# A change to a kernel

A Trainium2 kernel in raw Bass. Each change is traced through the code before it is run; then its result is given, and at the end why.

## The inputs

The reference program's inputs, by name, type and shape:

~~~text
r_dense_proj: float32 [2048, 128]
ids: int32 [2048, 26]
tbl_0: float32 [125000, 128]
tbl_1: float32 [1250, 128]
tbl_2: float32 [12500, 128]
tbl_3: float32 [1000, 128]
tbl_4: float32 [1250, 128]
tbl_5: float32 [12500, 128]
tbl_6: float32 [12500, 128]
tbl_7: float32 [12500, 128]
tbl_8: float32 [1000, 128]
tbl_9: float32 [1250, 128]
tbl_10: float32 [1000, 128]
tbl_11: float32 [12500, 128]
tbl_12: float32 [1000, 128]
tbl_13: float32 [1250, 128]
tbl_14: float32 [1000, 128]
tbl_15: float32 [1000, 128]
tbl_16: float32 [1250, 128]
tbl_17: float32 [12500, 128]
tbl_18: float32 [1250, 128]
tbl_19: float32 [12500, 128]
tbl_20: float32 [1250, 128]
tbl_21: float32 [1000, 128]
tbl_22: float32 [12500, 128]
tbl_23: float32 [1250, 128]
tbl_24: float32 [1250, 128]
tbl_25: float32 [1250, 128]
W_top1: float32 [607, 512]
b_top1: float32 [512]
W_top2: float32 [512, 256]
b_top2: float32 [256]
W_top3: float32 [256, 1]
~~~

## The kernel

This version passes the check below.

~~~python
from contextlib import ExitStack
import concourse.bass as bass
from concourse import mybir
F32 = mybir.dt.float32
F32R = mybir.dt.float32r
I32 = mybir.dt.int32
ACT = mybir.ActivationFunctionType
ALU = mybir.AluOpType
P = 128
BATCH, D = 2048, 128
NT = 26
NV = NT + 1
NM = NV - 1
NS = 32
HOT = (3, 8, 10, 12, 14, 15, 21)
COLD = tuple(t for t in range(NT) if t not in HOT)
ROWS_HOT = 1000
KT = 8
KP = ROWS_HOT // KT
NH, NC = len(HOT), len(COLD)
TILES = 2
CHUNK = TILES * P
CHUNKS = BATCH // CHUNK
GB = 4
TB = -(-NC // GB)
J = 4
GROUPS = CHUNK // J
GT = GROUPS // TILES
GG = 4
STEPS = GT // GG
GM = (J - 1) * NS + NV
HALF = KT // 2
HALVES = 2 * NH
H1, H2 = 512, 256
M1, M2 = H1 // P, H2 // P
NPAIR = NV * (NV - 1) // 2
TURNS = (NV - 1) // 2
ODD = [(n, m) for m in range(1, NV, 2) for n in range(m)]
EVEN = [(n, m) for m in range(2, NV, 2) for n in range(m)]
UP = 64
REST_ODD, REST_EVEN = len(ODD) - P, len(EVEN) - P
K3 = UP + REST_EVEN
ZW = P + K3
ZK = 3
ZROWS = (P, P, K3, P)
TRI = (range(0, 4), range(4, 7), range(7, 10), range(10, 13))
SLOTS = (0,) + tuple(1 + t for t in HOT) + tuple(1 + t for t in COLD)
TURN_AT = {STEPS - TB - 1 + b: b for b in range(TB)}
HOT_AT = {s: h for h, s in enumerate(s for s in range(2 * STEPS) if s % 8)}
MLP_ITEMS = [("z", 0), ("z", 1), ("h1", 0), ("h1", 1), ("h1", 2), ("h1", 3), ("h2", 0), ("h2", 1), ("y", 0)]
MLP_AT = dict(zip((1, 2, 4, 5, 7, 8, 10, 11, 13), MLP_ITEMS))
DENSE_AT = 14
W_ITEMS = 6
W_AT = dict(zip((1, 3, 5, 8, 10, 12), range(W_ITEMS)))
MLP_BANK = {item: n % 2 for n, item in enumerate(MLP_ITEMS)}
def w1_row(pair):
    a, b = sorted((SLOTS[pair[0]], SLOTS[pair[1]]))
    return D + a * NV - a * (a + 1) // 2 + b - a - 1
def zt_blocks(i):
    low, high = i * i, i * (i + 1)
    out = [(0, 0, 2 * i + 1, low)]
    here = min(max(P - high, 0), 2 * i + 2)
    if here:
        out.append((1, 0, here, high))
    if here < 2 * i + 2:
        out.append((1, here, 2 * i + 2, high + here + UP))
    return out
def dlrm_kernel(nc, idx, ids_rows, dense_t, hot_tables, cold_tables, w1_pairs, w1_dense, b1, w2, b2, w3, out):
    ctx = ExitStack()
    with ctx:
        def sb(name, shape, dt=F32):
            return ctx.enter_context(nc.sbuf_tensor(name, shape, dt))
        def sem(name):
            return ctx.enter_context(nc.semaphore(name))
        ident = sb("ident", [P, P])
        ones = sb("ones", [P, 1])
        row_no_i = sb("row_no_i", [P, KT], I32)
        row_no = sb("row_no", [P, KT])
        idx_sb = sb("idx_sb", [P, 2, TILES, NC], I32)
        ids_b = sb("ids_b", [P, 2, CHUNK], I32)
        tab_hi = sb("tab_hi", [P, NH, KT, D], F32R)
        tab_lo = sb("tab_lo", [P, NH, KT, D], F32R)
        onehot = sb("onehot", [P, 2, HALF, CHUNK], F32R)
        rows = sb("rows", [P, TILES, NC, D])
        X = sb("X", [P, 2, TILES * P * NS])
        G = sb("G", [P, NM, GROUPS])
        Zt = sb("Zt", [P, J, ZW])
        dense_x = sb("dense_x", [P, CHUNK])
        z_hi = sb("z_hi", [P, ZK + 1, CHUNK], F32R)
        z_lo = sb("z_lo", [P, ZK + 1, CHUNK], F32R)
        w1_hi = sb("w1_hi", [P, ZK + 1, H1], F32R)
        w1_lo = sb("w1_lo", [P, ZK + 1, H1], F32R)
        w2_hi = sb("w2_hi", [P, M1, H2], F32R)
        w2_lo = sb("w2_lo", [P, M1, H2], F32R)
        w3_sb = sb("w3_sb", [P, M2])
        b1_sb = sb("b1_sb", [P, M1])
        b2_sb = sb("b2_sb", [P, M2])
        h1_f = sb("h1_f", [P, 2, CHUNK])
        h1_hi = sb("h1_hi", [P, M1, CHUNK], F32R)
        h1_lo = sb("h1_lo", [P, M1, CHUNK], F32R)
        h2 = sb("h2", [P, M2, CHUNK])
        hw = sb("hw", [P, CHUNK])
        y_all = sb("y_all", [P, CHUNKS * TILES])
        y_sb = sb("y_sb", [CHUNKS * TILES, P])
        hot_raw = X[:, 1, 0:NH * KT * D].rearrange("p (q n) -> p q n", q=NH)
        ids_first_x = X[:, 1, NH * KT * D:(NH + 1) * KT * D].bitcast(I32).rearrange("p (q s) -> p q s", s=CHUNK)
        ids_first_g = G[:, :, :].rearrange("p m g -> p (m g)")[:, 0:(NH - 4) * CHUNK].bitcast(I32).rearrange(
            "p (q s) -> p q s", s=CHUNK)
        h1_stage = h1_f[:, :, :].rearrange("p k s -> p (k s)")
        h2_stage = h2[:, :, :].rearrange("p k s -> p (k s)")
        zt_stage = Zt[:, :, :].rearrange("p j z -> p (j z)")[:, 0:H1]
        w_raw = (h1_stage, zt_stage, h1_stage, h2_stage, zt_stage, h1_stage)
        def w_place(w1_part, w2_part, item):
            if item <= ZK:
                return w1_part[:, (ZK, 0, 1, 2)[item], :]
            k = 2 * (item - ZK - 1)
            return w2_part[:, k:k + 2, :].rearrange("p k n -> p (k n)")
        ps_ids = ctx.enter_context(nc.psum_tensor("ps_ids", [P, 2, CHUNK], F32))
        ps_hot = ctx.enter_context(nc.psum_tensor("ps_hot", [P, 512], F32))
        ps_xt = ctx.enter_context(nc.psum_tensor("ps_xt", [P, 2, 512], F32))
        ps_g = ctx.enter_context(nc.psum_tensor("ps_g", [P, 2, 512], F32))
        ps_m = ctx.enter_context(nc.psum_tensor("ps_m", [P, 2, 512], F32))
        idx_loaded = [[sem(f"idx_loaded_{x}_{t}") for t in range(TILES)] for x in range(2)]
        gathered = [[sem(f"gathered_{t}_{b}") for b in range(TB)] for t in range(TILES)]
        slots_free = sem("slots_free")
        ids_first_loaded = [sem(f"ids_first_loaded_{h}") for h in range(3)]
        ids_loaded = [sem(f"ids_loaded_{h}") for h in range(2)]
        ids_used = sem("ids_used")
        hot_loaded = [sem(f"hot_loaded_{q}") for q in range(NH)]
        w_loaded = [sem(f"w_loaded_{i}") for i in range(W_ITEMS)]
        small_loaded = sem("small_loaded")
        dense_x_loaded = sem("dense_x_loaded")
        ident_zero = sem("ident_zero")
        ident_ready = sem("ident_ready")
        ones_ready = sem("ones_ready")
        blanks_ready = sem("blanks_ready")
        iota_ready = sem("iota_ready")
        row_no_ready = sem("row_no_ready")
        hot_hi_ready = sem("hot_hi_ready")
        hot_ready = sem("hot_ready")
        wd_ready = sem("wd_ready")
        w_hi_ready = sem("w_hi_ready")
        w_ready = sem("w_ready")
        onehot_ready = sem("onehot_ready")
        onehot_used = sem("onehot_used")
        hot_in_x = sem("hot_in_x")
        dense_in_x = sem("dense_in_x")
        xt_done = sem("xt_done")
        xt_in_x = sem("xt_in_x")
        gram_done = sem("gram_done")
        gram_in_g = sem("gram_in_g")
        tri_done = sem("tri_done")
        zt_dve = sem("zt_dve")
        zt_act = sem("zt_act")
        z_done = sem("z_done")
        z_hi_ready = sem("z_hi_ready")
        zd_hi_ready = sem("zd_hi_ready")
        z_ready = sem("z_ready")
        zd_ready = sem("zd_ready")
        h1_done = sem("h1_done")
        h1_f_ready = sem("h1_f_ready")
        h1_hi_ready = sem("h1_hi_ready")
        h1_ready = sem("h1_ready")
        h2_done = sem("h2_done")
        h2_ready = sem("h2_ready")
        hw_first = sem("hw_first")
        hw_ready = sem("hw_ready")
        y_done = sem("y_done")
        y_ready = sem("y_ready")
        y_turned = sem("y_turned")
        y_sb_ready = sem("y_sb_ready")
        stored = sem("stored")
        block = ctx.enter_context(nc.Block())
        def all_chunks(eng, chunk):
            chunk(0, 0, 0)
            with eng.Fori(0, CHUNKS // 2 - 1) as i:
                chunk(2 * i + 1, 1, i)
                chunk(2 * i + 2, 0, i + 1)
            chunk(CHUNKS - 1, 1, CHUNKS // 2 - 1)
        def is_first(c):
            return isinstance(c, int) and c == 0
        def is_last(c):
            return isinstance(c, int) and c == CHUNKS - 1
        def ids_slot(x, n, q):
            before = NH * x + q
            return before % 2, NH * n + before // 2 + 1
        def dense_of(x):
            return X[:, x, :].rearrange("p (g j n) -> p j g n", j=J, n=NS)[:, :, :, 0]
        def split_samples(a):
            return a.rearrange("p (j g) -> p j g", j=J)
        def x_tile(x, t):
            return X[:, x, t * P * NS:(t + 1) * P * NS].rearrange("p (s n) -> p s n", n=NS)
        def tri_bank(i):
            return (ps_m[:, 1, :], ps_m[:, 0, :], ps_xt[:, 1, :], ps_xt[:, 0, :])[i]
        def pack_triangle(copy, i):
            for o, turn in enumerate(TRI[i]):
                for upper, n0, n1, col in zt_blocks(turn):
                    half = slice(UP * upper, UP * upper + GROUPS)
                    last = copy(Zt[half, :, col:col + n1 - n0],
                                tri_bank(i)[half, o * P:(o + 1) * P]
                                .rearrange("p (j n) -> p j n", j=J)[:, :, n0:n1])
            return last
        def z_parts(i, z):
            ps = ps_m[:, MLP_BANK["z", i], :].rearrange("p (j u g) -> p u j g", j=J, u=2)
            zz = z[:, :, :].rearrange("p k (j g) -> p k j g", j=J)
            if i == 0:
                return [(zz[:, 0:2, :, :], ps)]
            return [(zz[0:REST_ODD, 2, :, :], ps[0:REST_ODD, 0, :, :]), (zz[UP:K3, 2, :, :], ps[UP:K3, 1, :, :])]
        def load_w(eng, item):
            if item == 0:
                eng.dma_start(h1_stage, w1_dense[0:P, :]).then_inc(w_loaded[item], 16)
                eng.dma_start(h2_stage, w1_dense[P:2 * P, :]).then_inc(w_loaded[item], 16)
            elif item <= ZK:
                eng.dma_start(w_raw[item], w1_pairs[(item - 1) * P:item * P, :]).then_inc(w_loaded[item], 16)
            else:
                k = 2 * (item - ZK - 1)
                eng.dma_start(w_raw[item].rearrange("p (k n) -> p k n", k=2),
                              w2[k * P:(k + 2) * P, :].rearrange("(k p) n -> p k n", p=P)
                              ).then_inc(w_loaded[item], 16)
        @block.sync
        def _(sp):
            def load_idx(c, x):
                for t in range(TILES):
                    sp.dma_start(idx_sb[:, x, t, :], idx[:, bass.ds(TILES * c + t, 1), :].rearrange("p o q -> p (o q)")
                                 ).then_inc(idx_loaded[x][t], 16)
            def load_dense(c):
                sp.dma_start(dense_x[:, :], dense_t[:, bass.ds(c * CHUNK, CHUNK)]).then_inc(dense_x_loaded, 16)
            load_idx(0, 0)
            for part, (dst, q0, q1) in enumerate(((ids_first_x[0:KP, 0:1, :], 0, 1), (ids_first_x[0:KP, 1:4, :], 1, 4),
                                                  (ids_first_g[0:KP, :, :], 4, NH))):
                sp.dma_start(dst, ids_rows[0:1, q0:q1, :].broadcast_to([KP, q1 - q0, CHUNK])
                             ).then_inc(ids_first_loaded[part], 16)
            load_dense(0)
            sp.wait_ge(hot_loaded[NH - 1], 16)
            load_w(sp, 0)
            load_w(sp, 1)
            sp.dma_start(w3_sb[:, :], w3.rearrange("(k p) o -> p (k o)", p=P), allow_slow_non_contiguous=True
                         ).then_inc(small_loaded, 16)
            sp.dma_start(b1_sb[:, :], b1.rearrange("(k p) -> p k", p=P), allow_slow_non_contiguous=True
                         ).then_inc(small_loaded, 16)
            sp.dma_start(b2_sb[:, :], b2.rearrange("(k p) -> p k", p=P), allow_slow_non_contiguous=True
                         ).then_inc(small_loaded, 16)
            def chunk(c, x, n):
                if not is_last(c):
                    for q in range(NH):
                        if not (is_first(c) and q < 2):
                            sp.wait_ge(ids_used, NH * c + q - 1)
                        slot, _ = ids_slot(x, n, q)
                        sp.dma_start(ids_b[0:KP, slot:slot + 1, :],
                                     ids_rows[bass.ds(c + 1, 1), q:q + 1, :].broadcast_to([KP, 1, CHUNK])
                                     ).then_inc(ids_loaded[slot], 16)
                        if q == 1:
                            if not is_first(c):
                                sp.wait_ge(xt_done, TB * TILES * c)
                            load_idx(c + 1, 1 - x)
                            sp.wait_ge(dense_in_x, TILES * (c + 1))
                            load_dense(c + 1)
            all_chunks(sp, chunk)
            sp.wait_ge(y_sb_ready, 1)
            sp.dma_start(out.rearrange("(k p) o -> k (p o)", p=P), y_sb[:, :]).then_inc(stored, 16)
            sp.wait_ge(stored, 16)
        @block.gpsimd
        def _(pool):
            pool.iota(row_no_i[:, :], pattern=[[1, KT]], base=0, channel_multiplier=KT).then_inc(iota_ready, 1)
            pool.memset(ident[:, :], 0.0).then_inc(ident_zero, 1)
            pool.wait_ge(ident_zero, 1)
            pool.affine_select(out=ident[:, :], in_=ident[:, :], compare_op=ALU.not_equal, fill=1.0,
                               base=0, pattern=[[-1, P]], channel_multiplier=1).then_inc(ident_ready, 1)
            def chunk(c, x, n):
                for t in range(TILES):
                    for q in range(NC):
                        wait = q % GB == 0 and not is_first(c)
                        if wait:
                            pool.wait_ge(xt_done, TB * (TILES * (c - 1) + t) + q // GB + 1)
                        if q == 0:
                            pool.wait_ge(idx_loaded[x][t], 16 * (n + 1))
                        if wait:
                            pool.sem_inc(slots_free, 1)
                        pool.indirect_dma_start(rows[:, t, q, :], None, cold_tables[q],
                                                bass.IndirectOffsetOnAxis(ap=idx_sb[:, x, t, q:q + 1], axis=0)
                                                ).then_inc(gathered[t][q // GB], 16)
            all_chunks(pool, chunk)
        @block.tensor
        def _(pe):
            def hot_step(c, half):
                q, part = half // 2, half % 2
                pe.wait_ge(onehot_ready, HALVES * c + half + 1)
                if part == 0 and not (is_first(c) and q == 0):
                    pe.wait_ge(hot_in_x, NH * c + q)
                for w in (tab_hi, tab_lo):
                    if is_first(c) and part == 0:
                        pe.wait_ge(hot_hi_ready if w is tab_hi else hot_ready, q + 1)
                    for k in range(HALF):
                        last = nc.tensor.matmul(ps_hot[:, 0:CHUNK], w[0:KP, q, part * HALF + k, :],
                                                onehot[0:KP, part, k, :],
                                                start=(part == 0 and k == 0 and w is tab_hi),
                                                stop=(part == 1 and k == HALF - 1 and w is tab_lo))
                last.then_inc(onehot_used, 1)
            def turn_step(c, t, b):
                tables = range(GB * b, min(GB * (b + 1), NC))
                pe.wait_ge(gathered[t][b], 16 * len(tables) * (c + 1))
                if not (is_first(c) and TB * t + b < 2):
                    pe.wait_ge(xt_in_x, TB * (TILES * c + t) + b - 1)
                for i, q in enumerate(tables):
                    last = nc.tensor.transpose(ps_xt[:, (TB * t + b) % 2, i * P:(i + 1) * P],
                                               rows[:, t, q, :], ident[:, :])
                last.then_inc(xt_done, 1)
            def gram_step(c, x, t, b):
                k = TILES * c + t
                if b == 0:
                    pe.wait_ge(hot_in_x, NH * (c + 1))
                    pe.wait_ge(dense_in_x, TILES * (c + 1))
                    pe.wait_ge(xt_in_x, TB * (k + 1))
                if not (is_first(c) and t == 0 and b < 2):
                    pe.wait_ge(gram_in_g, STEPS * k + b - 1)
                for i in range(GG):
                    s0 = (GG * b + i) * J
                    four = x_tile(x, t)[:, s0:s0 + J, :]
                    last = nc.tensor.matmul(ps_g[0:GM, b % 2, i * J * NM:(i + 1) * J * NM],
                                            four.rearrange("p j n -> p (j n)")[:, 0:GM], four[:, :, 1:NV],
                                            start=True, stop=True)
                last.then_inc(gram_done, 1)
            def triangle(c):
                pe.wait_ge(gram_in_g, STEPS * TILES * (c + 1))
                for i, turns in enumerate(TRI):
                    if i < 2 and not is_first(c):
                        pe.wait_ge((h2_ready, y_ready)[i], (M2, 1)[i] * c)
                    elif i >= 2:
                        pe.wait_ge(xt_in_x, TB * (TILES * (c + 1) + (not is_last(c))) + i - 3)
                    for o, turn in enumerate(turns):
                        two = G[0:GM, 2 * turn:2 * turn + 2, :].rearrange("p m g -> p (m g)")
                        last = nc.tensor.transpose(tri_bank(i)[:, o * P:o * P + GM], two, ident[0:GM, 0:GM])
                    last.then_inc(tri_done, 1)
            def three_passes(acc, w_hi, w_lo, x_hi, x_lo, start, stop):
                nc.tensor.matmul(acc, w_hi, x_hi, start=start, stop=False)
                nc.tensor.matmul(acc, w_hi, x_lo, start=False, stop=False)
                return nc.tensor.matmul(acc, w_lo, x_hi, start=False, stop=stop)
            def mlp_item(u, what, i):
                bank = MLP_BANK[what, i]
                acc = ps_m[:, bank, 0:CHUNK]
                cols = slice(i * P, (i + 1) * P)
                if what == "z":
                    pe.wait_ge(zt_dve, 2 * (u + 1))
                    pe.wait_ge(zt_act, 2 * (u + 1))
                    width = (P, K3)[i]
                    for j in range(J):
                        last = nc.tensor.transpose(ps_m[0:width, bank, j * P:(j + 1) * P],
                                                   Zt[:, j, P * i:P * i + width], ident[:, :])
                    last.then_inc(z_done, 1)
                elif what == "h1":
                    if i == 0:
                        pe.wait_ge(zd_ready, u + 1)
                        pe.wait_ge(z_ready, 2 * u + 1)
                    if i >= 2:
                        pe.wait_ge(h1_f_ready, M1 * u + i - 1)
                    for k in (ZK, 0, 1, 2):
                        r = ZROWS[k]
                        if i == 0 and k == 2:
                            pe.wait_ge(z_ready, 2 * u + 2)
                        last = three_passes(acc, w1_hi[0:r, k, cols], w1_lo[0:r, k, cols], z_hi[0:r, k, :],
                                            z_lo[0:r, k, :], k == ZK, k == ZK - 1)
                    last.then_inc(h1_done, 1)
                elif what == "h2":
                    for k in range(M1):
                        if i == 0 and k in (0, M1 - 1):
                            pe.wait_ge(h1_ready, M1 * u + max(k, M1 - 2) + 1)
                        last = three_passes(acc, w2_hi[:, k, cols], w2_lo[:, k, cols], h1_hi[:, k, :],
                                            h1_lo[:, k, :], k == 0, k == M1 - 1)
                    last.then_inc(h2_done, 1)
                else:
                    pe.wait_ge(hw_ready, u + 1)
                    for h in range(TILES):
                        last = nc.tensor.matmul(ps_m[:, bank, h:h + 1], hw[:, h * P:(h + 1) * P], ones[:, :],
                                                start=True, stop=True)
                    last.then_inc(y_done, 1)
            def chunk(c, x, n):
                for s in range(TILES * STEPS):
                    t, b = divmod(s, STEPS)
                    gram_step(c, x, t, b)
                    if b in TURN_AT:
                        if t < TILES - 1:
                            turn_step(c, t + 1, TURN_AT[b])
                        elif not is_last(c):
                            turn_step(c + 1, 0, TURN_AT[b])
                    if s in HOT_AT and not is_last(c):
                        hot_step(c + 1, HOT_AT[s])
                    if s in MLP_AT and not is_first(c):
                        mlp_item(c - 1, *MLP_AT[s])
                triangle(c)
                if is_first(c):
                    pe.wait_ge(w_ready, W_ITEMS)
                    pe.wait_ge(ones_ready, 1)
                    pe.wait_ge(blanks_ready, 5)
            for q in range(NH):
                hot_step(0, 2 * q)
                hot_step(0, 2 * q + 1)
                if q == NH - TB:
                    pe.wait_ge(ident_ready, 1)
                if q >= NH - TB:
                    turn_step(0, 0, q - (NH - TB))
            pe.wait_ge(blanks_ready, 3)
            all_chunks(pe, chunk)
            for item in MLP_ITEMS:
                mlp_item(CHUNKS - 1, *item)
            pe.wait_ge(y_ready, CHUNKS)
            nc.tensor.transpose(ps_m[0:CHUNKS * TILES, 1, 0:P], y_all[:, :], ident[:, :]).then_inc(y_turned, 1)
        @block.scalar
        def _(act):
            def hot_evac(c, x, q, body=None):
                act.wait_ge(onehot_used, HALVES * c + 2 * q + 2)
                if q == 0:
                    act.wait_ge(dense_x_loaded, 16 * (c + 1))
                    if body is not None and not is_first(body):
                        act.wait_ge(zd_ready, body)
                    for t in range(TILES):
                        nc.scalar.copy(x_tile(x, t)[:, :, 0].rearrange("p (g j) -> p g j", j=J),
                                       dense_x[:, :].rearrange("p (j g) -> p g j", j=J)[:, GT * t:GT * (t + 1), :]
                                       ).then_inc(dense_in_x, 1)
                nc.scalar.copy(X[:, x, :].rearrange("p (s n) -> p s n", n=NS)[:, :, 1 + q],
                               ps_hot[:, 0:CHUNK]).then_inc(hot_in_x, 1)
            def turn_evac(c, x, t, b):
                act.wait_ge(xt_done, TB * (TILES * c + t) + b + 1)
                n0, n = 1 + NH + GB * b, min(GB, NC - GB * b)
                nc.scalar.copy(x_tile(x, t)[:, :, n0:n0 + n],
                               ps_xt[:, (TB * t + b) % 2, 0:n * P].rearrange("p (n s) -> p s n", n=n)
                               ).then_inc(xt_in_x, 1)
            def gram_evac(c, t, b):
                act.wait_ge(gram_done, STEPS * (TILES * c + t) + b + 1)
                g0 = GT * t + GG * b
                for j in range(J):
                    rows_j = slice(NS * j, min(NS * (j + 1), GM))
                    last = nc.scalar.copy(
                        G[rows_j, :, g0:g0 + GG],
                        ps_g[rows_j, b % 2, 0:GG * J * NM]
                        .rearrange("p (i m) -> p m i", i=GG)[:, NM * j:NM * (j + 1), :])
                last.then_inc(gram_in_g, 1)
            def mlp_item(u, what, i):
                bank = MLP_BANK[what, i]
                if what == "z":
                    act.wait_ge(z_done, 2 * u + i + 1)
                    for dst, src in z_parts(i, z_hi):
                        last = nc.scalar.copy(dst, src)
                    last.then_inc(z_hi_ready, 1)
                elif what == "h1":
                    act.wait_ge(h1_done, M1 * u + i + 1)
                    if i >= 2:
                        act.wait_ge(h1_ready, M1 * u + i - 1)
                    nc.scalar.activation(h1_f[:, i % 2, :], ps_m[:, bank, 0:CHUNK], ACT.Relu,
                                         bias=b1_sb[:, i:i + 1]).then_inc(h1_f_ready, 1)
                    act.wait_ge(h1_f_ready, M1 * u + i + 1)
                    nc.scalar.copy(h1_hi[:, i, :], h1_f[:, i % 2, :]).then_inc(h1_hi_ready, 1)
                elif what == "h2":
                    act.wait_ge(h2_done, M2 * u + i + 1)
                    nc.scalar.activation(h2[:, i, :], ps_m[:, bank, 0:CHUNK], ACT.Relu,
                                         bias=b2_sb[:, i:i + 1]).then_inc(h2_ready, 1)
            def w_item(i):
                if i == 0:
                    act.wait_ge(wd_ready, 1)
                else:
                    act.wait_ge(w_loaded[i], 16)
                nc.scalar.copy(w_place(w1_hi, w2_hi, i), w_raw[i]).then_inc(w_hi_ready, 1)
                if i in (1, 2, 3):
                    act.wait_ge(w_ready, i)
                    for later in ((2, 3), (4,), (5,))[i - 1]:
                        load_w(act, later)
            def dense_to_z(c, x):
                if not is_first(c):
                    act.wait_ge(h1_done, M1 * c)
                nc.scalar.copy(split_samples(z_hi[:, ZK, :]), dense_of(x)).then_inc(zd_hi_ready, 1)
            def chunk(c, x, n):
                if not is_first(c):
                    act.wait_ge(tri_done, len(TRI) * c)
                for s in range(TILES * STEPS):
                    t, b = divmod(s, STEPS)
                    gram_evac(c, t, b)
                    if b in TURN_AT:
                        if t < TILES - 1:
                            turn_evac(c, x, t + 1, TURN_AT[b])
                        elif not is_last(c):
                            turn_evac(c + 1, 1 - x, 0, TURN_AT[b])
                    if s in HOT_AT and HOT_AT[s] % 2 == 1 and not is_last(c):
                        hot_evac(c + 1, 1 - x, HOT_AT[s] // 2, c)
                    if s in W_AT and is_first(c):
                        w_item(W_AT[s])
                    if s in MLP_AT and not is_first(c):
                        mlp_item(c - 1, *MLP_AT[s])
                    if s == DENSE_AT:
                        dense_to_z(c, x)
                if is_first(c):
                    act.wait_ge(blanks_ready, 5)
                for i in (1, 3):
                    act.wait_ge(tri_done, len(TRI) * c + i + 1)
                    pack_triangle(nc.scalar.copy, i).then_inc(zt_act, 1)
            act.wait_ge(iota_ready, 1)
            nc.scalar.copy(row_no[:, :], row_no_i[:, :]).then_inc(row_no_ready, 1)
            for q in range(NH):
                act.dma_start(hot_raw[0:KP, q, :], hot_tables[q].rearrange("(p k) d -> p (k d)", k=KT)
                              ).then_inc(hot_loaded[q], 16)
            def hot_hi(q):
                act.wait_ge(hot_loaded[q], 16)
                nc.scalar.copy(tab_hi[0:KP, q, :, :].rearrange("p k d -> p (k d)"), hot_raw[0:KP, q, :]
                               ).then_inc(hot_hi_ready, 1)
            hot_hi(0)
            hot_hi(1)
            for q in range(NH):
                if q + 2 < NH:
                    hot_hi(q + 2)
                hot_evac(0, 0, q)
                if q >= NH - TB:
                    turn_evac(0, 0, 0, q - (NH - TB))
            act.wait_ge(small_loaded, 48)
            all_chunks(act, chunk)
            for item in MLP_ITEMS:
                mlp_item(CHUNKS - 1, *item)
        @block.vector
        def _(dve):
            def onehot_columns(ids, part):
                for k in range(HALF):
                    kk = part * HALF + k
                    last = nc.vector.tensor_scalar(onehot[0:KP, part, k, :], ids, row_no[0:KP, kk:kk + 1], None,
                                                   ALU.is_equal)
                last.then_inc(onehot_ready, 1)
            def make_onehot(c, x, n, half):
                q, part = half // 2, half % 2
                slot, count = ids_slot(x, n, q)
                if part == 0:
                    dve.wait_ge(ids_loaded[slot], 16 * count)
                    nc.vector.tensor_copy(ps_ids[0:KP, slot, :], ids_b[0:KP, slot, :]).then_inc(ids_used, 1)
                    dve.wait_ge(ids_used, NH * (c - 1) + q + 1)
                dve.wait_ge(onehot_used, HALVES * c + half - 1)
                onehot_columns(ps_ids[0:KP, slot, :], part)
            def mlp_item(u, what, i):
                if what == "z":
                    dve.wait_ge(z_hi_ready, 2 * u + i + 1)
                    for (lo, src), (hi, _) in zip(z_parts(i, z_lo), z_parts(i, z_hi)):
                        last = nc.vector.tensor_tensor(lo, src, hi, ALU.subtract)
                    last.then_inc(z_ready, 1)
                elif what == "h1":
                    dve.wait_ge(h1_hi_ready, M1 * u + i + 1)
                    nc.vector.tensor_tensor(h1_lo[:, i, :], h1_f[:, i % 2, :], h1_hi[:, i, :],
                                            ALU.subtract).then_inc(h1_ready, 1)
                elif what == "h2":
                    dve.wait_ge(h2_ready, M2 * u + i + 1)
                    if i == 0:
                        nc.vector.tensor_scalar(hw[:, :], h2[:, 0, :], w3_sb[:, 0:1], None, ALU.mult
                                                ).then_inc(hw_first, 1)
                    else:
                        dve.wait_ge(hw_first, u + 1)
                        nc.vector.scalar_tensor_tensor(hw[:, :], h2[:, i, :], w3_sb[:, i:i + 1], hw[:, :],
                                                       ALU.mult, ALU.add).then_inc(hw_ready, 1)
                else:
                    dve.wait_ge(y_done, u + 1)
                    nc.vector.tensor_copy(y_all[:, bass.ds(TILES * u, TILES)],
                                          ps_m[:, MLP_BANK["y", 0], 0:TILES]).then_inc(y_ready, 1)
            def w_item(i):
                if i == 0:
                    dve.wait_ge(w_loaded[i], 32)
                    nc.vector.tensor_tensor(w_raw[0], w_raw[0], h2_stage, ALU.add).then_inc(wd_ready, 1)
                    dve.wait_ge(wd_ready, 1)
                dve.wait_ge(w_hi_ready, i + 1)
                nc.vector.tensor_tensor(w_place(w1_lo, w2_lo, i), w_raw[i], w_place(w1_hi, w2_hi, i),
                                        ALU.subtract).then_inc(w_ready, 1)
                if i == W_ITEMS - 1:
                    dve.wait_ge(w_ready, W_ITEMS)
                    nc.vector.memset(Zt[:, :, :], 0.0).then_inc(blanks_ready, 1)
                    dve.wait_ge(blanks_ready, 5)
            def pack(c):
                for i in (0, 2):
                    dve.wait_ge(tri_done, len(TRI) * c + i + 1)
                    pack_triangle(nc.vector.tensor_copy, i).then_inc(zt_dve, 1)
            def chunk(c, x, n):
                if not is_last(c):
                    make_onehot(c + 1, x, n, 0)
                    make_onehot(c + 1, x, n, 1)
                if not is_first(c):
                    pack(c - 1)
                for s in range(TILES * STEPS):
                    if HOT_AT.get(s + 2, 0) >= 2 and not is_last(c):
                        make_onehot(c + 1, x, n, HOT_AT[s + 2])
                    if s in W_AT and is_first(c):
                        w_item(W_AT[s])
                    if s in MLP_AT and not is_first(c):
                        mlp_item(c - 1, *MLP_AT[s])
                    if s == DENSE_AT:
                        dve.wait_ge(zd_hi_ready, c + 1)
                        nc.vector.tensor_tensor(split_samples(z_lo[:, ZK, :]), dense_of(x),
                                                split_samples(z_hi[:, ZK, :]), ALU.subtract).then_inc(zd_ready, 1)
            def clear_blanks(x):
                nc.vector.memset(X[:, x, :].rearrange("p (s n) -> p s n", n=NS)[:, :, NV:NS], 0.0
                                 ).then_inc(blanks_ready, 1)
            nc.vector.memset(ones[:, :], 1.0).then_inc(ones_ready, 1)
            nc.vector.memset(z_hi[0:K3, 2, :].bitcast(F32), 0.0).then_inc(blanks_ready, 1)
            nc.vector.memset(z_lo[0:K3, 2, :].bitcast(F32), 0.0).then_inc(blanks_ready, 1)
            clear_blanks(0)
            dve.wait_ge(row_no_ready, 1)
            def split_table(q):
                dve.wait_ge(hot_hi_ready, q + 1)
                nc.vector.tensor_tensor(tab_lo[0:KP, q, :, :].rearrange("p k d -> p (k d)"), hot_raw[0:KP, q, :],
                                        tab_hi[0:KP, q, :, :].rearrange("p k d -> p (k d)"),
                                        ALU.subtract).then_inc(hot_ready, 1)
            for q in range(NH):
                if q > 0:
                    split_table(q)
                for part in range(2):
                    if q in (0, 1, 4) and part == 0:
                        dve.wait_ge(ids_first_loaded[(0, 1, 4).index(q)], 16)
                    if q > 0:
                        dve.wait_ge(onehot_used, 2 * q + part - 1)
                    onehot_columns((ids_first_x[0:KP, q, :] if q < 4 else ids_first_g[0:KP, q - 4, :]), part)
                if q == 0:
                    split_table(q)
            dve.wait_ge(hot_ready, NH)
            dve.wait_ge(onehot_ready, HALVES)
            clear_blanks(1)
            dve.wait_ge(small_loaded, 48)
            all_chunks(dve, chunk)
            pack(CHUNKS - 1)
            for item in MLP_ITEMS:
                mlp_item(CHUNKS - 1, *item)
            dve.wait_ge(y_turned, 1)
            nc.vector.tensor_copy(y_sb[:, :], ps_m[0:CHUNKS * TILES, 1, 0:P]).then_inc(y_sb_ready, 1)
def kernel(**inputs):
    import numpy as np
    import concourse.bacc as bacc
    from concourse.bass_utils import run_bass_kernel_spmd
    a = {n: np.asarray(v) for n, v in inputs.items()}
    ids = a["ids"].reshape(CHUNKS, J, TILES, GT, NT)
    idx = np.ascontiguousarray(ids[..., list(COLD)].transpose(3, 1, 0, 2, 4)).reshape(P, CHUNKS * TILES, NC)
    ids_rows = np.ascontiguousarray(ids[..., list(HOT)].transpose(0, 4, 2, 3, 1)).reshape(CHUNKS, NH, CHUNK)
    w1 = a["W_top1"]
    w1_pairs = np.zeros((ZK * P, H1), w1.dtype)
    w1_pairs[0:P] = w1[[w1_row(p) for p in ODD[:P]]]
    w1_pairs[P:2 * P] = w1[[w1_row(p) for p in EVEN[:P]]]
    w1_pairs[2 * P:2 * P + REST_ODD] = w1[[w1_row(p) for p in ODD[P:]]]
    w1_pairs[2 * P + UP:2 * P + K3] = w1[[w1_row(p) for p in EVEN[P:]]]
    arrays = {
        "idx": idx,
        "ids_rows": ids_rows,
        "dense_t": np.ascontiguousarray(a["r_dense_proj"].T),
        "w1_pairs": w1_pairs,
        "w1_dense": np.ascontiguousarray(np.concatenate([w1[0:D], w1[D + NPAIR:]])),
        "b1": a["b_top1"], "w2": a["W_top2"], "b2": a["b_top2"], "w3": a["W_top3"],
    }
    for t in HOT + COLD:
        arrays[f"tbl_{t}"] = a[f"tbl_{t}"]
    nc = bacc.Bacc("TRN2", target_bir_lowering=False, num_devices=1)
    ap = {n: nc.dram_tensor(n, v.shape, mybir.dt.from_np(v.dtype), kind="ExternalInput").ap()
          for n, v in arrays.items()}
    out = nc.dram_tensor("out", (BATCH, 1), F32, kind="ExternalOutput").ap()
    dlrm_kernel(nc, ap["idx"], ap["ids_rows"], ap["dense_t"], [ap[f"tbl_{t}"] for t in HOT],
                [ap[f"tbl_{t}"] for t in COLD], ap["w1_pairs"], ap["w1_dense"], ap["b1"], ap["w2"], ap["b2"],
                ap["w3"], out)
    r = run_bass_kernel_spmd(nc, [arrays], core_ids=[0])
    return r.results[0]["out"]
~~~

## The check

Each version is built for the chip and then run in the instruction-level simulator with its race detector on. The run must end, and the outputs must be finite and agree with the reference within bounds. A version can fail by a data race, a semaphore race, a deadlock, NaN or inf, wrong values, a read of memory that it has not written, or a refusal by the build. The simulator fills memory that was never written with NaN and refuses most reads of bytes that still belong to an earlier tile.

## Change 1, to the kernel above

~~~diff
--- before.py
+++ after.py
@@ -14,6 +14,8 @@
 NS = 32
 HOT = (3, 8, 10, 12, 14, 15, 21)
 COLD = tuple(t for t in range(NT) if t not in HOT)
+EARLY = 4
+LATE = len(HOT) - EARLY
 ROWS_HOT = 1000
 KT = 8
 KP = ROWS_HOT // KT
@@ -48,8 +50,8 @@
 TURN_AT = {STEPS - TB - 1 + b: b for b in range(TB)}
 HOT_AT = {s: h for h, s in enumerate(s for s in range(2 * STEPS) if s % 8)}
 MLP_ITEMS = [("z", 0), ("z", 1), ("h1", 0), ("h1", 1), ("h1", 2), ("h1", 3), ("h2", 0), ("h2", 1), ("y", 0)]
-MLP_AT = dict(zip((1, 2, 4, 5, 7, 8, 10, 11, 13), MLP_ITEMS))
-DENSE_AT = 14
+MLP_AT = dict(zip((2, 3, 5, 6, 8, 9, 11, 12, 14), MLP_ITEMS))
+DENSE_AT = 13
 W_ITEMS = 6
 W_AT = dict(zip((1, 3, 5, 8, 10, 12), range(W_ITEMS)))
 MLP_BANK = {item: n % 2 for n, item in enumerate(MLP_ITEMS)}
@@ -65,7 +67,7 @@
     if here < 2 * i + 2:
         out.append((1, here, 2 * i + 2, high + here + UP))
     return out
-def dlrm_kernel(nc, idx, ids_rows, dense_t, hot_tables, cold_tables, w1_pairs, w1_dense, b1, w2, b2, w3, out):
+def dlrm_kernel(nc, idx, idx_late, ids_rows, dense_t, hot_tables, cold_tables, w1_pairs, w1_dense, b1, w2, b2, w3, out):
     ctx = ExitStack()
     with ctx:
         def sb(name, shape, dt=F32):
@@ -77,6 +79,7 @@
         row_no_i = sb("row_no_i", [P, KT], I32)
         row_no = sb("row_no", [P, KT])
         idx_sb = sb("idx_sb", [P, 2, TILES, NC], I32)
+        idx_late_sb = sb("idx_late_sb", [P, TILES, LATE], I32)
         ids_b = sb("ids_b", [P, 2, CHUNK], I32)
         tab_hi = sb("tab_hi", [P, NH, KT, D], F32R)
         tab_lo = sb("tab_lo", [P, NH, KT, D], F32R)
@@ -103,9 +106,9 @@
         y_all = sb("y_all", [P, CHUNKS * TILES])
         y_sb = sb("y_sb", [CHUNKS * TILES, P])
         hot_raw = X[:, 1, 0:NH * KT * D].rearrange("p (q n) -> p q n", q=NH)
-        ids_first_x = X[:, 1, NH * KT * D:(NH + 1) * KT * D].bitcast(I32).rearrange("p (q s) -> p q s", s=CHUNK)
-        ids_first_g = G[:, :, :].rearrange("p m g -> p (m g)")[:, 0:(NH - 4) * CHUNK].bitcast(I32).rearrange(
-            "p (q s) -> p q s", s=CHUNK)
+        ids_first = X[:, 1, NH * KT * D:(NH + 1) * KT * D].bitcast(I32).rearrange("p (q s) -> p q s", q=EARLY)
+        rows_late = (G[:, :, :].rearrange("p m g -> p (m g)")[:, 0:LATE * D],
+                     Zt[:, :, :].rearrange("p j z -> p (j z)")[:, H1:H1 + LATE * D])
         h1_stage = h1_f[:, :, :].rearrange("p k s -> p (k s)")
         h2_stage = h2[:, :, :].rearrange("p k s -> p (k s)")
         zt_stage = Zt[:, :, :].rearrange("p j z -> p (j z)")[:, 0:H1]
@@ -122,6 +125,10 @@
         ps_m = ctx.enter_context(nc.psum_tensor("ps_m", [P, 2, 512], F32))
         idx_loaded = [[sem(f"idx_loaded_{x}_{t}") for t in range(TILES)] for x in range(2)]
         gathered = [[sem(f"gathered_{t}_{b}") for b in range(TB)] for t in range(TILES)]
+        idx_late_loaded = sem("idx_late_loaded")
+        gathered_late = [sem(f"gathered_late_{t}") for t in range(TILES)]
+        late_done = sem("late_done")
+        late_in_x = sem("late_in_x")
         slots_free = sem("slots_free")
         ids_first_loaded = [sem(f"ids_first_loaded_{h}") for h in range(3)]
         ids_loaded = [sem(f"ids_loaded_{h}") for h in range(2)]
@@ -181,6 +188,8 @@
             return isinstance(c, int) and c == 0
         def is_last(c):
             return isinstance(c, int) and c == CHUNKS - 1
+        def onehot_count(c, half):
+            return 1 + (2 * LATE if is_first(c) and half == 2 * EARLY - 1 else 0)
         def ids_slot(x, n, q):
             before = NH * x + q
             return before % 2, NH * n + before // 2 + 1
@@ -226,10 +235,10 @@
             def load_dense(c):
                 sp.dma_start(dense_x[:, :], dense_t[:, bass.ds(c * CHUNK, CHUNK)]).then_inc(dense_x_loaded, 16)
             load_idx(0, 0)
-            for part, (dst, q0, q1) in enumerate(((ids_first_x[0:KP, 0:1, :], 0, 1), (ids_first_x[0:KP, 1:4, :], 1, 4),
-                                                  (ids_first_g[0:KP, :, :], 4, NH))):
-                sp.dma_start(dst, ids_rows[0:1, q0:q1, :].broadcast_to([KP, q1 - q0, CHUNK])
+            for part, (q0, q1) in enumerate(((0, 1), (1, 2), (2, EARLY))):
+                sp.dma_start(ids_first[0:KP, q0:q1, :], ids_rows[0:1, q0:q1, :].broadcast_to([KP, q1 - q0, CHUNK])
                              ).then_inc(ids_first_loaded[part], 16)
+            sp.dma_start(idx_late_sb[:, :, :], idx_late).then_inc(idx_late_loaded, 16)
             load_dense(0)
             sp.wait_ge(hot_loaded[NH - 1], 16)
             load_w(sp, 0)
@@ -279,6 +288,13 @@
                         pool.indirect_dma_start(rows[:, t, q, :], None, cold_tables[q],
                                                 bass.IndirectOffsetOnAxis(ap=idx_sb[:, x, t, q:q + 1], axis=0)
                                                 ).then_inc(gathered[t][q // GB], 16)
+                    if is_first(c):
+                        if t == 0:
+                            pool.wait_ge(idx_late_loaded, 16)
+                        for q in range(LATE):
+                            pool.indirect_dma_start(rows_late[t][:, q * D:(q + 1) * D], None, hot_tables[EARLY + q],
+                                                    bass.IndirectOffsetOnAxis(ap=idx_late_sb[:, t, q:q + 1], axis=0)
+                                                    ).then_inc(gathered_late[t], 16)
             all_chunks(pool, chunk)
         @block.tensor
         def _(pe):
@@ -288,14 +304,14 @@
                 if part == 0 and not (is_first(c) and q == 0):
                     pe.wait_ge(hot_in_x, NH * c + q)
                 for w in (tab_hi, tab_lo):
-                    if is_first(c) and part == 0:
+                    if isinstance(c, int) and c < 2 and part == 0:
                         pe.wait_ge(hot_hi_ready if w is tab_hi else hot_ready, q + 1)
                     for k in range(HALF):
                         last = nc.tensor.matmul(ps_hot[:, 0:CHUNK], w[0:KP, q, part * HALF + k, :],
                                                 onehot[0:KP, part, k, :],
                                                 start=(part == 0 and k == 0 and w is tab_hi),
                                                 stop=(part == 1 and k == HALF - 1 and w is tab_lo))
-                last.then_inc(onehot_used, 1)
+                last.then_inc(onehot_used, onehot_count(c, half))
             def turn_step(c, t, b):
                 tables = range(GB * b, min(GB * (b + 1), NC))
                 pe.wait_ge(gathered[t][b], 16 * len(tables) * (c + 1))
@@ -305,12 +321,20 @@
                     last = nc.tensor.transpose(ps_xt[:, (TB * t + b) % 2, i * P:(i + 1) * P],
                                                rows[:, t, q, :], ident[:, :])
                 last.then_inc(xt_done, 1)
+            def turn_late(t):
+                pe.wait_ge(gathered_late[t], 16 * LATE)
+                for q in range(LATE):
+                    last = nc.tensor.transpose(ps_m[:, t, q * P:(q + 1) * P], rows_late[t][:, q * D:(q + 1) * D],
+                                               ident[:, :])
+                last.then_inc(late_done, 1)
             def gram_step(c, x, t, b):
                 k = TILES * c + t
                 if b == 0:
                     pe.wait_ge(hot_in_x, NH * (c + 1))
                     pe.wait_ge(dense_in_x, TILES * (c + 1))
                     pe.wait_ge(xt_in_x, TB * (k + 1))
+                    if is_first(c):
+                        pe.wait_ge(late_in_x, t + 1)
                 if not (is_first(c) and t == 0 and b < 2):
                     pe.wait_ge(gram_in_g, STEPS * k + b - 1)
                 for i in range(GG):
@@ -380,6 +404,8 @@
                     if b in TURN_AT:
                         if t < TILES - 1:
                             turn_step(c, t + 1, TURN_AT[b])
+                            if is_first(c) and TURN_AT[b] == TB - 1:
+                                turn_late(1)
                         elif not is_last(c):
                             turn_step(c + 1, 0, TURN_AT[b])
                     if s in HOT_AT and not is_last(c):
@@ -391,13 +417,15 @@
                     pe.wait_ge(w_ready, W_ITEMS)
                     pe.wait_ge(ones_ready, 1)
                     pe.wait_ge(blanks_ready, 5)
-            for q in range(NH):
+            for q in range(EARLY):
                 hot_step(0, 2 * q)
                 hot_step(0, 2 * q + 1)
-                if q == NH - TB:
+                if q == EARLY - 2:
                     pe.wait_ge(ident_ready, 1)
-                if q >= NH - TB:
-                    turn_step(0, 0, q - (NH - TB))
+                    turn_step(0, 0, 0)
+            for b in range(1, TB):
+                turn_step(0, 0, b)
+            turn_late(0)
             pe.wait_ge(blanks_ready, 3)
             all_chunks(pe, chunk)
             for item in MLP_ITEMS:
@@ -408,6 +436,9 @@
         def _(act):
             def hot_evac(c, x, q, body=None):
                 act.wait_ge(onehot_used, HALVES * c + 2 * q + 2)
+                if q == 0 and body is not None and is_first(body):
+                    act.wait_ge(hot_ready, NH)
+                    act.wait_ge(onehot_ready, HALVES)
                 if q == 0:
                     act.wait_ge(dense_x_loaded, 16 * (c + 1))
                     if body is not None and not is_first(body):
@@ -417,13 +448,17 @@
                                        dense_x[:, :].rearrange("p (j g) -> p g j", j=J)[:, GT * t:GT * (t + 1), :]
                                        ).then_inc(dense_in_x, 1)
                 nc.scalar.copy(X[:, x, :].rearrange("p (s n) -> p s n", n=NS)[:, :, 1 + q],
-                               ps_hot[:, 0:CHUNK]).then_inc(hot_in_x, 1)
+                               ps_hot[:, 0:CHUNK]).then_inc(hot_in_x, 1 if body is not None or q < EARLY - 1 else 1 + LATE)
             def turn_evac(c, x, t, b):
                 act.wait_ge(xt_done, TB * (TILES * c + t) + b + 1)
                 n0, n = 1 + NH + GB * b, min(GB, NC - GB * b)
                 nc.scalar.copy(x_tile(x, t)[:, :, n0:n0 + n],
                                ps_xt[:, (TB * t + b) % 2, 0:n * P].rearrange("p (n s) -> p s n", n=n)
                                ).then_inc(xt_in_x, 1)
+            def late_evac(t):
+                act.wait_ge(late_done, t + 1)
+                nc.scalar.copy(x_tile(0, t)[:, :, 1 + EARLY:1 + NH],
+                               ps_m[:, t, 0:LATE * P].rearrange("p (n s) -> p s n", n=LATE)).then_inc(late_in_x, 1)
             def gram_evac(c, t, b):
                 act.wait_ge(gram_done, STEPS * (TILES * c + t) + b + 1)
                 g0 = GT * t + GG * b
@@ -476,6 +511,8 @@
                     if b in TURN_AT:
                         if t < TILES - 1:
                             turn_evac(c, x, t + 1, TURN_AT[b])
+                            if is_first(c) and TURN_AT[b] == TB - 1:
+                                late_evac(1)
                         elif not is_last(c):
                             turn_evac(c + 1, 1 - x, 0, TURN_AT[b])
                     if s in HOT_AT and HOT_AT[s] % 2 == 1 and not is_last(c):
@@ -502,24 +539,28 @@
                                ).then_inc(hot_hi_ready, 1)
             hot_hi(0)
             hot_hi(1)
-            for q in range(NH):
-                if q + 2 < NH:
-                    hot_hi(q + 2)
+            for q in range(EARLY):
+                hot_hi(q + 2)
                 hot_evac(0, 0, q)
-                if q >= NH - TB:
-                    turn_evac(0, 0, 0, q - (NH - TB))
+                if q == EARLY - 2:
+                    turn_evac(0, 0, 0, 0)
+            turn_evac(0, 0, 0, 1)
+            hot_hi(EARLY + 2)
+            for b in range(2, TB):
+                turn_evac(0, 0, 0, b)
+            late_evac(0)
             act.wait_ge(small_loaded, 48)
             all_chunks(act, chunk)
             for item in MLP_ITEMS:
                 mlp_item(CHUNKS - 1, *item)
         @block.vector
         def _(dve):
-            def onehot_columns(ids, part):
+            def onehot_columns(ids, part, count=1):
                 for k in range(HALF):
                     kk = part * HALF + k
                     last = nc.vector.tensor_scalar(onehot[0:KP, part, k, :], ids, row_no[0:KP, kk:kk + 1], None,
                                                    ALU.is_equal)
-                last.then_inc(onehot_ready, 1)
+                last.then_inc(onehot_ready, count)
             def make_onehot(c, x, n, half):
                 q, part = half // 2, half % 2
                 slot, count = ids_slot(x, n, q)
@@ -598,17 +639,19 @@
                 nc.vector.tensor_tensor(tab_lo[0:KP, q, :, :].rearrange("p k d -> p (k d)"), hot_raw[0:KP, q, :],
                                         tab_hi[0:KP, q, :, :].rearrange("p k d -> p (k d)"),
                                         ALU.subtract).then_inc(hot_ready, 1)
-            for q in range(NH):
+            for q in range(EARLY):
                 if q > 0:
                     split_table(q)
                 for part in range(2):
-                    if q in (0, 1, 4) and part == 0:
-                        dve.wait_ge(ids_first_loaded[(0, 1, 4).index(q)], 16)
+                    if q < 3 and part == 0:
+                        dve.wait_ge(ids_first_loaded[q], 16)
                     if q > 0:
                         dve.wait_ge(onehot_used, 2 * q + part - 1)
-                    onehot_columns((ids_first_x[0:KP, q, :] if q < 4 else ids_first_g[0:KP, q - 4, :]), part)
+                    onehot_columns(ids_first[0:KP, q, :], part, onehot_count(0, 2 * q + part))
                 if q == 0:
                     split_table(q)
+            for q in range(EARLY, NH):
+                split_table(q)
             dve.wait_ge(hot_ready, NH)
             dve.wait_ge(onehot_ready, HALVES)
             clear_blanks(1)
@@ -626,6 +669,7 @@
     a = {n: np.asarray(v) for n, v in inputs.items()}
     ids = a["ids"].reshape(CHUNKS, J, TILES, GT, NT)
     idx = np.ascontiguousarray(ids[..., list(COLD)].transpose(3, 1, 0, 2, 4)).reshape(P, CHUNKS * TILES, NC)
+    idx_late = np.ascontiguousarray(ids[0][..., list(HOT[EARLY:])].transpose(2, 0, 1, 3)).reshape(P, TILES, LATE)
     ids_rows = np.ascontiguousarray(ids[..., list(HOT)].transpose(0, 4, 2, 3, 1)).reshape(CHUNKS, NH, CHUNK)
     w1 = a["W_top1"]
     w1_pairs = np.zeros((ZK * P, H1), w1.dtype)
@@ -635,6 +679,7 @@
     w1_pairs[2 * P + UP:2 * P + K3] = w1[[w1_row(p) for p in EVEN[P:]]]
     arrays = {
         "idx": idx,
+        "idx_late": idx_late,
         "ids_rows": ids_rows,
         "dense_t": np.ascontiguousarray(a["r_dense_proj"].T),
         "w1_pairs": w1_pairs,
@@ -647,7 +692,7 @@
     ap = {n: nc.dram_tensor(n, v.shape, mybir.dt.from_np(v.dtype), kind="ExternalInput").ap()
           for n, v in arrays.items()}
     out = nc.dram_tensor("out", (BATCH, 1), F32, kind="ExternalOutput").ap()
-    dlrm_kernel(nc, ap["idx"], ap["ids_rows"], ap["dense_t"], [ap[f"tbl_{t}"] for t in HOT],
+    dlrm_kernel(nc, ap["idx"], ap["idx_late"], ap["ids_rows"], ap["dense_t"], [ap[f"tbl_{t}"] for t in HOT],
                 [ap[f"tbl_{t}"] for t in COLD], ap["w1_pairs"], ap["w1_dense"], ap["b1"], ap["w2"], ap["b2"],
                 ap["w3"], out)
     r = run_bass_kernel_spmd(nc, [arrays], core_ids=[0])
~~~

### Trace

1. Hunks in order.
- Constants: EARLY=4, LATE=3. MLP_AT moves to 2,3,5,6,8,9,11,12,14 and DENSE_AT to 13.
- New `idx_late` input and `idx_late_sb` [P,2,3].
- `ids_first` now holds four tables in X[:,1]. `rows_late` aliases G columns 0:384 and Zt columns 512:896.
- Four new semaphore names: `idx_late_loaded`, `gathered_late` (two), `late_done`, `late_in_x`.
- `onehot_count` enlarges the increments of `onehot_ready` and `onehot_used`.
- SP loads ids in parts (0,1),(1,2),(2,4), then `idx_late_sb`.
- Pool adds three gathers per tile in chunk 0.
- PE: table waits extend to c<2. `turn_late` writes ps_m bank t. The prologue runs four hot tables.
- ACT: new waits in `hot_evac`, `hot_in_x` +4, `late_evac`, prologue reordered.
- DVE: four one-hot tables, then splits 4..6.
- Host: builds `idx_late`.

2. Constants. NC=19, TB=5, STEPS=8, HALVES=14. TURN_AT is 2..6 to 0..4. HOT_AT is 1..7 to 0..6 and 9..15 to 7..13.

3. Space. X 65536, tab 57344, onehot 8192, rows 19456, G 6656, Zt 3936, dense_x 1024, z 8192, w1 16384, w2 8192, h1_f 2048, h1 8192, h2 2048, hw 1024 make 208224. The small buffers (ident 512, ids_b 2048, idx_sb 304, y_sb 512, y_all 64, the rest 100) make 211764. The new buffer adds 24, giving 211788 against about 208 KiB. Padding the small tensors to 32 bytes adds roughly a hundred. It fits.

4. Aliases in range? G has 26*64=1664 columns, so 0:384 is inside. REST_ODD=41, REST_EVEN=54, K3=118, ZW=246, so Zt has 984 columns; 512:896 is inside and disjoint from `zt_stage` 0:512. `ids_first` is 1024 columns, 4*256, right after `hot_raw`.

5. `onehot_ready`: DVE halves 0..6 add 1 each and half 7 adds 1+6, so 7 goes to 14. PE half 7 waits for 8, met only by that jump. Chunk 1 half 0 waits for 15. `onehot_used` likewise: 7 to 14. DVE `make_onehot(1, half 0)` waits 14+0-1=13, reachable only at 14, when halves 6 and 7 are both consumed. Half 1 waits 14, half 2 waits 15. ACT `hot_evac(0,0,3)` waits 8. All consistent.

6. `hot_in_x`: q=0..2 add 1, q=3 adds 1+3, total 7. PE `hot_step(0, q=3)` waits 3; `hot_step(1, 0)` waits 7, which also protects ps_hot. Gram waits 7. The slots 5..7 that this no longer covers are covered by `pe.wait_ge(late_in_x, t + 1)`. Are increments of 7 and 4 legal on a compute instruction? The Trainium skill's overview lists compute semaphores as incrementing by 1, without saying that a larger step is refused; this stays a residual risk of a refusal.

7. Prologue order. PE: hot 0,1,2, turn 0, hot 3, turns 1..4, late 0. ACT: hi(0),hi(1); then hi(2)/evac 0, hi(3)/evac 1, hi(4)/evac 2, turn_evac 0, hi(5)/evac 3, turn_evac 1, hi(6), turn_evac 2..4, late_evac 0. PE turn b=2 waits xt_in_x>=1, and so on. DVE: split(0..3) needs hi up to 4 total; split(4..6) waits hi 5..7. ACT reaching hi(6) needs PE turn 1, which needs gathers and hot half 7, and that half itself waits only for DVE one-hots; half 6 before it needs table 3 and evac 2, which ACT issues before hi(6). No cycle.

8. Does ACT overwrite `hot_raw` or `ids_first` while DVE still reads? `hot_evac(1,1,0,body=0)` at s=2 waits `hot_ready` 7 and `onehot_ready` 14 before the dense copy. `turn_evac(1,...)` into X[:,1] comes at s>=10 on the same engine. `clear_blanks(1)` follows DVE's waits for `hot_ready` 7, each split having waited for `hot_hi_ready`, so ACT's reads are done too. Covered.

9. Tables of chunk 1: `isinstance(c, int) and c < 2` makes `hot_step(1, 2q)` wait hi q+1 and lo q+1, so tables 4..6 are ready. In the loop c is an expression; by then chunk 1's steps have passed those waits.

10. `rows_late[0]` in G: Pool gathers after `idx_late_loaded` 16; three DMAs share `gathered_late[0]`, and PE waits the full 48. The first G overwrite is `gram_evac(0,0,0)`, after `late_evac(0)` waited `late_done` 1. The former ids in G are gone, so no earlier writer collides.

11. `rows_late[1]` in Zt: PE reads at s=6 of chunk 0. The DVE memset of all Zt at s=12 could race; it follows `dve.wait_ge(w_hi_ready, i + 1)` with 6. ACT produces that sixth increment after `late_evac(1)` at s=6 waited `late_done` 2. The chain gather, PE, ACT, DVE is complete.

12. ps_m banks. `turn_late(0)` uses bank 0, `turn_late(1)` bank 1, columns 0:384. `triangle(0)` has no i<2 wait for chunk 0 and writes banks 1 and 0. PE already waited `late_in_x` 1 at s=0 and 2 at s=8, so ACT's reads ended. MLP items begin in chunk 1. Closed.

13. Values. `idx_late` is ids[0] as (J,TILES,GT,3) transposed to (GT,J,TILES,3): partition 4g+j, the same as `idx`. The transpose gives [D, sample], and `late_evac` puts table q in slot 5+q, which is 1+EARLY+q. `x_tile(0,t)` matches turn_evac's order. Offsets are read per partition from an I32 tile, as for the cold gathers.

14. MLP shift. z0 at s=2: PE waits zt_dve and zt_act, both packed before or at the start of the chunk. DVE at s makes the half for s+2 before its MLP item, needing PE's hot step at s, which precedes PE's MLP item at s. h1 now falls at 5,6,8,9, so `dense_to_z` at 13 waiting h1_done 4c is met; DVE's z_lo write follows `zd_hi_ready`. y at 14 needs h2 at 11 and 12; DVE at 13 waits on ACT at 13, which needs gram 13 and hot half 11 only. `triangle(c)` waits y_ready c, raised at s=14. Does y at 14 hold DVE's 13? No, the order is the same on all engines.

15. X dense reuse: `hot_evac` q=0 of body c waits zd_ready c, raised in chunk c-1 at s=13. Still ahead.

16. PE placement of `turn_late(1)` follows `turn_step(0,1,4)` and precedes `hot_step` at s=6; ACT mirrors it: turn_evac, late_evac, hot_evac. Chunk 0 Pool gathers have no slot waits, so 48 arrives.

17. Weighing: no fault found. The riskiest new access is the gather into Zt against the memset, closed by `w_hi_ready` 6 after `late_evac(1)`. The multi-step increments are the remaining doubt. The forecast is a pass.

Verdict before the run: it passes the check (chance of passing: 90 in 100).

### Result

The version failed with a data race.

~~~text
PsumBankConflict: PSUM bank conflict (core 0): PE WRITE(ps_xt) and the earlier DVE READ(ps_xt) both use PSUM bank 3, partitions 0-31, and nothing orders them: the earlier instruction is DVE instruction #138 and engine PE is only synchronized with DVE instructions through #121.
Prior Instruction I-3838 : DVE TensorCopy out=[dt.float32@Zt_set+81:[[984, 64], [246, 4], [1, 19]]] in=[dt.float32@ps_xt_set+768:[[1024, 64], [32, 4], [1, 19]]] 
Current Instruction I-1381 :  PE Matmult wait:S[xt_in_x]>=R[PE_tmp_1378] out=[dt.float32@ps_xt_set+512:[[1024, 128], [1, 128]]] in=[dt.float32@ident_set:[[128, 128], [1, 128]], dt.float32@rows_set+2432:[[4864, 128], [1, 128]]] start_tensor_calc=True stop_tensor_calc=True is_transpose=True tile_size=(128, 128) tile_position=(0, 0) 
~~~

## Trying a fix

DVE reads `ps_xt_set+768` into `Zt_set+81`: turn 9 of `pack_triangle` for `i=2`, so `tri_bank(2)`, which is `ps_xt[:, 1, :]`. PE writes `ps_xt_set+512` from `rows_set+2432`, that is `rows[:, 1, 0, :]`: `turn_step(c, 1, 0)` at s=2, bank (5+0)%2=1. Its `xt_in_x` wait covers only ACT. The one-hots awaited at s=1 and 2 precede `pack(c - 1)` on DVE. Formerly the z item at s=1 waited `zt_dve` before this turn; the changed `MLP_AT` puts it at s=2, after the turn. The repair must order the pack before the turn. A wait there keeps the new schedule, which restoring s=1 would not. The turn at s=3 uses bank 0, read by ACT, whose later `gram_in_g` increments already order it.

~~~diff
--- before.py
+++ after.py
@@ -404,4 +404,6 @@
                     if b in TURN_AT:
                         if t < TILES - 1:
+                            if TURN_AT[b] == 0 and not is_first(c):
+                                pe.wait_ge(zt_dve, 2 * c)
                             turn_step(c, t + 1, TURN_AT[b])
                             if is_first(c) and TURN_AT[b] == TB - 1:
~~~

After `pack(c - 1)` the count of `zt_dve` is 2c, so the PE wait orders both DVE packs before bank 1 is rewritten. DVE needs only `tri_done` and one-hot consumption from the previous chunk to get there, so no cycle appears. The z item already waits for the same count. No space is added. The remaining risk is another fault in a later chunk that this one hid; the other PSUM handovers were recounted and hold. Chance of passing: 90 in 100.

The patched version passed the check.

The run confirms that the added wait removes the reported conflict and that no other fault shows in this check; the patched version was not run on a chip. The patch cures the fault: 2c is the count after both DVE packs of chunk c-1. PE gives up any overlap of turn 0 with those packs. The forecast's "DVE needs only `tri_done` and one-hot consumption" is false: `make_onehot` also waits on `ids_loaded` and `ids_used`. The finding of no cycle stands.

## Why change 1 failed

The rule that decides the case is that a quadrant of a PSUM bank may be rewritten only after its last reader on another engine is known to be done. It comes from the handover of `ps_xt` between `triangle` and `turn_step`. Before the change, the z item's wait at s=1 protected the turn at s=2.

A chip could be harmed too (not run): PE may overwrite triangle values not yet packed, and the Trainium skill's PSUM page says a TensorE write at the same time as a VectorE read of one bank and quadrant raises `PSUM_COLLISION`, the colliding read mostly getting wrong data.

The trace in hindsight. Step 14 failed: "z0 at s=2: PE waits zt_dve and zt_act, both packed before or at the start of the chunk." It checked that the moved item finds its own inputs ready. It did not ask what else on PE had relied on that item's waits at s=1. Step 2 had already set down that `TURN_AT` begins at 2, and the PE loop prints `turn_step` ahead of `mlp_item` within one s.

Step 12 followed only `tri_bank` 0 and 1, in `ps_m`, against the new `turn_late`; no step visited banks 2 and 3, which are `ps_xt`, against the next chunk's turns. Taking c=1, s=2 and listing PE's waits so far in that chunk would have shown only `gram_in_g`, `onehot_ready`, `xt_in_x`, `gathered` and the hot and dense counts, none of which depends on `pack(0)`. Step 17's "no fault found" falls with that.

Step 14's claim that ACT at 13 "needs gram 13 and hot half 11 only" is also too narrow: `turn_evac` there waits `xt_done` and `dense_to_z` waits `h1_done`, though PE signals both by s=13, so its finding of no cycle stands. Steps 3, 5 and 6 recount correctly, and the larger increments that steps 6 and 17 doubted pass the check in the patched version.

To carry over. When a change to a schedule moves an item that carries waits, list the instructions of the same engine between its old and new place, the same step's earlier calls included, and check that another wait covers the last reader of each buffer they overwrite and the writer of each buffer they read.
